# Vector-engine prologue reordered: second half of the time-encoding angles and the key-mask preparation moved to later steps of the warm-up pass

A Trainium2 kernel in raw Bass, reviewed for correctness before it was run.

## The reference

~~~python
import numpy as np
import jax
import jax.numpy as jnp
def _softmax(x, axis=-1):
    return jax.nn.softmax(x, axis=axis)
def _gelu(x):
    return jax.nn.gelu(x, approximate=True)
def _silu(x):
    return jax.nn.silu(x)
def _sigmoid(x):
    return jax.nn.sigmoid(x)
def _layernorm(x, axis=-1, eps=1e-05):
    m = jnp.mean(x, axis=axis, keepdims=True)
    v = jnp.var(x, axis=axis, keepdims=True)
    return (x - m) / jnp.sqrt(v + eps)
def _scatter_add(tgt, idx, src, axis=0):
    return tgt.at[idx].add(src)
def _segment_sum(src, seg, n):
    return jax.ops.segment_sum(src, seg, n)
kernel_name = 'mk_lm_tower_d1_tok_ids512_r4_702f9e'
def setup_inputs(seed: int=0):
    np.random.seed(seed)
    _w = jnp.asarray
    def _rec_inputs():
        import jax
        import jax.numpy as jnp
        _rk = jax.random.key(seed)
        x = jax.random.randint(jax.random.fold_in(_rk, 1), (4, 512), 0, 32, jnp.int32)
        fside_BS_event_times = 49.562 + 29.0317 * jax.random.normal(jax.random.fold_in(_rk, 21), (4, 512), jnp.float32)
        mask_BS_i1_0 = jnp.where(jnp.ones((4, 512), dtype=bool), 1, 0).astype(jnp.int32)
        return (x, fside_BS_event_times, mask_BS_i1_0)
    x, fside_BS_event_times, mask_BS_i1_0 = _rec_inputs()
    def _L0_tok_setup():
        import jax, jax.numpy as jnp
        import numpy as np
        EPS = 1e-05
        NEG_INF = -1000000000.0
        def _layernorm(x, g, b):
            mu = x.mean(-1, keepdims=True)
            var = x.var(-1, keepdims=True)
            return (x - mu) / jnp.sqrt(var + EPS) * g + b
        def _time_encoding(t, d_model):
            i = jnp.arange(d_model)
            div_term = jnp.exp((2.0 * (i // 2)).astype(jnp.float32) * (-np.log(10000.0) / d_model))
            phase = t[..., None] * div_term
            return jnp.where(i % 2 == 0, jnp.sin(phase), jnp.cos(phase))
        key = jax.random.key(seed)
        B, S, D, H, L, V, PAD = (16, 256, 128, 4, 4, 32, 0)
        ks = jax.random.split(key, 12)
        event_times = jax.random.uniform(ks[0], (B, S), dtype=jnp.float32) * 100.0
        event_types = jax.random.randint(ks[1], (B, S), 0, V)
        non_pad_mask = jnp.ones((B, S), dtype=jnp.int32)
        type_emb = (jax.random.normal(ks[2], (V, D), dtype=jnp.float32) * 0.02).at[PAD].set(0.0)
        def w(k):
            return jax.random.normal(k, (H, L, D, D), dtype=jnp.float32) / np.sqrt(D)
        Wq, Wk, Wv, Wo = (w(ks[3]), w(ks[4]), w(ks[5]), w(ks[6]))
        zb = jnp.zeros((H, L, D), dtype=jnp.float32)
        return dict(event_types=event_types, event_times=event_times, non_pad_mask=non_pad_mask, type_emb=type_emb, Wq=Wq, bq=zb, Wk=Wk, bk=zb, Wv=Wv, bv=zb, Wo=Wo, bo=zb, ln_scale=jnp.ones((H, L, D), dtype=jnp.float32), ln_bias=zb, final_scale=jnp.ones((D,), dtype=jnp.float32), final_bias=jnp.zeros((D,), dtype=jnp.float32))
    _L0_tok_all = _L0_tok_setup()
    _L0_tok_in = {k: v for k, v in _L0_tok_all.items() if k in ('type_emb', 'Wq', 'bq', 'Wk', 'bk', 'Wv', 'bv', 'Wo', 'bo', 'ln_scale', 'ln_bias', 'final_scale', 'final_bias')}
    del _L0_tok_all
    def _L0_attn_setup():
        import jax, jax.numpy as jnp
        import numpy as np
        key = jax.random.key(seed)
        x = jax.random.normal(key, (4, 1024, 128), dtype=jnp.float32)
        return {'x': x}
    _L0_attn_all = _L0_attn_setup()
    _L0_attn_in = {k: v for k, v in _L0_attn_all.items() if k in ()}
    del _L0_attn_all
    def _L0_ffn_setup():
        import jax, jax.numpy as jnp
        import numpy as np
        CAPACITY_FACTOR = 1.2
        key = jax.random.key(seed)
        k1, k2, k3 = jax.random.split(key, 3)
        B, S, D, E = (8, 1024, 128, 16)
        x = jax.random.normal(k1, (B, S, D), dtype=jnp.float32)
        switch_w = jax.random.normal(k2, (E, D), dtype=jnp.float32) * 0.02
        switch_b = jnp.zeros((E,), dtype=jnp.float32)
        expert_w = jax.random.normal(k3, (E, D, D), dtype=jnp.float32) * 0.02
        expert_b = jnp.zeros((E, D), dtype=jnp.float32)
        return {'x': x, 'switch_w': switch_w, 'switch_b': switch_b, 'expert_w': expert_w, 'expert_b': expert_b}
    _L0_ffn_all = _L0_ffn_setup()
    _L0_ffn_in = {k: v for k, v in _L0_ffn_all.items() if k in ('switch_w', 'switch_b', 'expert_w', 'expert_b')}
    del _L0_ffn_all
    return {'x': x, 'fside_BS_event_times': fside_BS_event_times, 'mask_BS_i1_0': mask_BS_i1_0, 'L0_tok_type_emb': _L0_tok_in['type_emb'], 'L0_tok_Wq': _L0_tok_in['Wq'], 'L0_tok_bq': _L0_tok_in['bq'], 'L0_tok_Wk': _L0_tok_in['Wk'], 'L0_tok_bk': _L0_tok_in['bk'], 'L0_tok_Wv': _L0_tok_in['Wv'], 'L0_tok_bv': _L0_tok_in['bv'], 'L0_tok_Wo': _L0_tok_in['Wo'], 'L0_tok_bo': _L0_tok_in['bo'], 'L0_tok_ln_scale': _L0_tok_in['ln_scale'], 'L0_tok_ln_bias': _L0_tok_in['ln_bias'], 'L0_tok_final_scale': _L0_tok_in['final_scale'], 'L0_tok_final_bias': _L0_tok_in['final_bias'], 'L0_ffn_switch_w': _L0_ffn_in['switch_w'], 'L0_ffn_switch_b': _L0_ffn_in['switch_b'], 'L0_ffn_expert_w': _L0_ffn_in['expert_w'], 'L0_ffn_expert_b': _L0_ffn_in['expert_b']}
def reference(x, fside_BS_event_times, mask_BS_i1_0, L0_tok_type_emb, L0_tok_Wq, L0_tok_bq, L0_tok_Wk, L0_tok_bk, L0_tok_Wv, L0_tok_bv, L0_tok_Wo, L0_tok_bo, L0_tok_ln_scale, L0_tok_ln_bias, L0_tok_final_scale, L0_tok_final_bias, L0_ffn_switch_w, L0_ffn_switch_b, L0_ffn_expert_w, L0_ffn_expert_b):
    import jax
    import jax.numpy as jnp
    def _L0_tok_ref(event_types, event_times, non_pad_mask, type_emb, Wq, bq, Wk, bk, Wv, bv, Wo, bo, ln_scale, ln_bias, final_scale, final_bias):
        import jax, jax.numpy as jnp
        import numpy as np
        EPS = 1e-05
        NEG_INF = -1000000000.0
        def _layernorm(x, g, b):
            mu = x.mean(-1, keepdims=True)
            var = x.var(-1, keepdims=True)
            return (x - mu) / jnp.sqrt(var + EPS) * g + b
        def _time_encoding(t, d_model):
            i = jnp.arange(d_model)
            div_term = jnp.exp((2.0 * (i // 2)).astype(jnp.float32) * (-np.log(10000.0) / d_model))
            phase = t[..., None] * div_term
            return jnp.where(i % 2 == 0, jnp.sin(phase), jnp.cos(phase))
        D = type_emb.shape[1]
        L = Wq.shape[1]
        enc_input = _time_encoding(event_times, D) + type_emb[event_types]
        mask3 = non_pad_mask[:, None, :]
        scale = 1.0 / np.sqrt(D)
        def run_head(hp):
            wq, bq_, wk, bk_, wv, bv_, wo, bo_, g, b = hp
            x = enc_input
            for l in range(L):
                xn = _layernorm(x, g[l], b[l])
                q = xn @ wq[l] + bq_[l]
                k = xn @ wk[l] + bk_[l]
                v = xn @ wv[l] + bv_[l]
                scores = jnp.einsum('bqd,bkd->bqk', q, k) * scale
                scores = jnp.where(mask3 == 0, NEG_INF, scores)
                a = jax.nn.softmax(scores, axis=-1)
                o = jnp.einsum('bqk,bkd->bqd', a, v) @ wo[l] + bo_[l]
                x = x + o
            return x
        heads = jax.vmap(run_head)((Wq, bq, Wk, bk, Wv, bv, Wo, bo, ln_scale, ln_bias))
        return _layernorm(heads.mean(0), final_scale, final_bias)
    def _L0_attn_ref(x):
        import jax, jax.numpy as jnp
        import numpy as np
        raw_weights = jnp.einsum('btk,bsk->bts', x, x)
        weights = jax.nn.softmax(raw_weights, axis=2)
        y = jnp.einsum('bts,bsk->btk', weights, x)
        return y
    def _L0_ffn_ref(x, switch_w, switch_b, expert_w, expert_b):
        import jax, jax.numpy as jnp
        import numpy as np
        CAPACITY_FACTOR = 1.2
        B, S, D = x.shape
        E = switch_w.shape[0]
        N = B * S
        xf = x.reshape(N, D)
        logits = xf @ switch_w.T + switch_b
        probs = jax.nn.softmax(logits, axis=-1)
        route_probs = jnp.max(probs, axis=-1)
        routes = jnp.argmax(probs, axis=-1)
        oh = jax.nn.one_hot(routes, E, dtype=jnp.int32)
        pos = jnp.take_along_axis(jnp.cumsum(oh, axis=0), routes[:, None], axis=1)[:, 0] - 1
        capacity = int(CAPACITY_FACTOR * N / E)
        keep = pos < capacity
        buf = jnp.zeros((E, capacity, D), dtype=xf.dtype).at[routes, pos].set(xf)
        y = jnp.einsum('ecd,efd->ecf', buf, expert_w) + expert_b[:, None, :]
        gathered = y[routes, jnp.minimum(pos, capacity - 1)]
        out = jnp.where(keep[:, None], gathered, xf) * route_probs[:, None]
        return out.reshape(B, S, D)
    h = _L0_tok_ref(x, fside_BS_event_times, mask_BS_i1_0, L0_tok_type_emb, L0_tok_Wq, L0_tok_bq, L0_tok_Wk, L0_tok_bk, L0_tok_Wv, L0_tok_bv, L0_tok_Wo, L0_tok_bo, L0_tok_ln_scale, L0_tok_ln_bias, L0_tok_final_scale, L0_tok_final_bias)
    h = h + _L0_attn_ref(_layernorm(h, axis=-1))
    h = h + _L0_ffn_ref(_layernorm(h, axis=-1), L0_ffn_switch_w, L0_ffn_switch_b, L0_ffn_expert_w, L0_ffn_expert_b)
    return h
_drawn_inputs = setup_inputs
def setup_inputs(seed=0):
    import zlib
    import numpy as np
    out = dict(_drawn_inputs(seed))
    spreads = {'L0_tok_bq': (0.0, 0.421),
     'L0_tok_bk': (0.0, 0.8),
     'L0_tok_bv': (0.0, 0.1),
     'L0_tok_bo': (0.0, 0.1),
     'L0_tok_ln_scale': (1.0, 0.2),
     'L0_tok_ln_bias': (0.0, 0.1),
     'L0_tok_final_scale': (1.0, 0.2),
     'L0_tok_final_bias': (0.0, 0.1),
     'L0_ffn_switch_b': (0.0, 0.367),
     'L0_ffn_expert_b': (0.0, 0.8)}
    factors = {'L0_tok_type_emb': 4.087, 'L0_ffn_switch_w': 3.946, 'L0_ffn_expert_w': 8.0}
    for name, (base, spread) in spreads.items():
        noise = np.random.default_rng([zlib.crc32(name.encode()), seed]).standard_normal(out[name].shape)
        drawn = base * np.exp(spread * noise) if base else spread * noise
        out[name] = jnp.asarray(drawn.astype(out[name].dtype))
    for name, factor in factors.items():
        out[name] = (out[name] * factor).astype(out[name].dtype)
    return out
~~~

## The kernel before

This version passed the check below.

Parts that the change does not touch are left out, as marked.

~~~python
from contextlib import ExitStack
import numpy as np
import concourse.bass as bass
from concourse import mybir
F32 = mybir.dt.float32
F32R = mybir.dt.float32r
BF16 = mybir.dt.bfloat16
I32 = mybir.dt.int32
U32 = mybir.dt.uint32
ALU = mybir.AluOpType
ACT = mybir.ActivationFunctionType
AX = mybir.AxisListType
P = 128
B, S = 4, 512
NC = S // P
NT = B * NC
H, L, V, E = 4, 4, 32, 16
NG = H * L
NU = NG * B
CAP = int(1.2 * B * S / E)
EPS = 1e-5
NEG = -1e9
SCALE = 1.0 / np.sqrt(P)
BIG = 1.5 * 2.0 ** 23
TWO_PI = 2.0 * np.pi
# ... lines 26 to 28 left out
PI_MAX = 3.1415925
NORMS = [(0, "heads"), (0, "y"), (1, "heads"), (1, "y"), (2, "heads"), (2, "y"), (3, "heads"), (0, "x3"),
         (3, "y"), (1, "x3"), (2, "x3"), (3, "x3")]
TURNS = [(0, "y"), (1, "y"), (2, "y"), (0, "x3"), (3, "y"), (1, "x3"), (2, "x3"), (3, "x3")]
ROW_BQ, ROW_BK, ROW_BV, ROW_LNB, ROW_LNS, ROW_EB, ROW_SW, ROW_END = 0, 16, 32, 48, 64, 80, 96, 112
C_ID, C_IOTA, C_DIV, C_FOLD, C_TRI, C_END = 0, 128, 145, 209, 337, 465
# ... lines 35 to 47 left out
def tower(nc, ids, times, mask, type_emb, Wq, bq, Wk, bk, Wv, bv, Wo, bo, ln_scale, ln_bias,
          final_scale, final_bias, switch_w, switch_b, expert_w, expert_b, const, out):
    with ExitStack() as ctx:
        def sb(name, shape, dt=F32):
            return ctx.enter_context(nc.sbuf_tensor(name, shape, dt))
        def sem(name):
            return ctx.enter_context(nc.semaphore(name))
        bank = [ctx.enter_context(nc.psum_tensor(f"bank{i}", [P, 512], F32)) for i in range(8)]
        SC = bank[0:2]
        SA = bank[2:4]
        TB = bank[4]
        XB = bank[5]
        OB = [t[:, 0:258].rearrange("p (c d) -> p c d", c=2) for t in bank[6:8]]
        EW = [XB, XB, bank[2], bank[3]]
        EMB = [bank[i] for i in (1, 2, 6, 7)]
        LOGIT = TB[:, 0:NC * E].rearrange("p (c e) -> p c e", e=E)
        CUM = TB[:, 0:NC * E].rearrange("p (c e) -> p c e", e=E)
        K = sb("K", [P, C_END])
# ... lines 66 to 92 left out
        X = sb("X", [P, H, B, S])
# ... lines 94 to 145 left out
        rows_ready, cols_turned, cols_ready = map(sem, "rows_ready cols_turned cols_ready".split())
        onehot_ready, emb_ready, angle_ready, turns_ready, wave_ready = map(
            sem, "onehot_ready emb_ready angle_ready turns_ready wave_ready".split())
        x_ready, some_ready, mask_ready, setup = map(
            sem, "x_ready some_ready mask_ready setup".split())
# ... lines 151 to 172 left out
        def unit(g, j, ahead):
            gg, b = g + (j + ahead) // B, (j + ahead) % B
            if isinstance(gg, int) and not 0 <= gg < NG:
                return None
            return gg, b, gg * B + b
        def next_pair(g):
            return None if isinstance(g, int) and not 0 <= g < NG - 1 else g + 1
        def last_pair(g):
            return isinstance(g, int) and g == NG - 1
        def at_least(eng, s, n):
            if not isinstance(n, int) or n > 0:
                eng.wait_ge(s, n)
        def apart(eng, s, n):
            at_least(eng, s, n)
            if not isinstance(n, int):
                eng.sem_inc(passed, 1)
        def run_steps(step):
# ... lines 190 to 210 left out
        def _(sp):
# ... lines 212 to 226 left out
            def step(g, j):
                gw = next_pair(g)
                if j == 0 and gw is not None:
                    load_pair(gw)
                if isinstance(g, int) and g == -1 and j == 0:
                    sp.dma_start(ew[:, :, :], expert_w.rearrange("e f d -> f e d")).then_inc(ld_tail, 16)
                    sp.dma_start(fin_s[:, :], final_scale.unsqueeze(0).to_broadcast([P, P])).then_inc(ld_tail, 16)
                    sp.dma_start(fin_b[:, :], final_bias.unsqueeze(0).to_broadcast([P, P])).then_inc(ld_tail, 16)
                if isinstance(g, int) and g == -1:
                    sp.wait_ge(x_ready, j + 1)
                    sp.dma_start(X[:, 1:H, j, :], X[:, 0:1, j, :].to_broadcast([P, H - 1, S])).then_inc(x_copied[j], 16)
# ... lines 238 to 245 left out
        def _(pe):
# ... lines 247 to 269 left out
            def times_values(u, kc):
                g, b, n = u
                at_least(pe, exp_done, NC * n + kc + 1)
                if kc == 0:
                    at_least(pe, x_updated, n)
                    if isinstance(g, int) and n == 0:
                        pe.wait_ge(x_ready, B)
                for c in range(NC):
# ... lines 278 to 281 left out
            def rough_scores(u, c):
                g, b, n = u
                if c == 0:
                    at_least(pe, th_ready, n + 1)
                    if isinstance(g, int) and n == 0:
                        pe.wait_ge(x_ready, 2)
                at_least(pe, max_ready, NC * n + c - 1)
# ... lines 289 to 341 left out
            def step(g, j):
# ... lines 343 to 347 left out
                if nxt: rough_scores(nxt, 0)
                if j == 2 and gw is not None or isinstance(g, int) and (g, j) == (-1, 2):
                    at_least(pe, w_ready, g + 2)
                if last_pair(g) and j >= 2: turn_experts(2 * j - 4)
# ... lines 352 to 477 left out
        def _(act):
# ... lines 479 to 506 left out
            def step(g, j):
                now, nxt, nxt2 = (unit(g, j, a) for a in (0, 1, 2))
                gw = next_pair(g)
                if isinstance(g, int) and (g, j) == (-1, 3):
                    waves(2)
                    waves(3)
                if j == 2 and gw is not None:
                    copy_fold_2(gw)
                if isinstance(g, int) and (g, j) == (0, 0):
                    act.wait_ge(mask_ready, 1)
                if now: exps(now, 0)
                if last_pair(g) and j >= 2: experts_high(2 * j - 4)
                if nxt2:
                    at_least(act, zt_ready, nxt2[2] + 1)
                    act.copy(zh[nxt2[1]][:, :], XB[:, :]).then_inc(zhi_ready, 1)
                    act.copy(zT[nxt2[1]][:, :], XB[:, :]).then_inc(zt_copied, 1)
                if now: exps(now, 1)
                if j == 1 and gw is not None:
                    copy_fold_1(gw)
                if now: exps(now, 2)
                if nxt:
                    at_least(act, inj_ready, nxt[2] + 1)
                    act.activation(th[nxt[1] % 2][0:1, :], TB[0:1, :], ACT.Identity,
                                   scale=some_key[0:1, nxt[1]:nxt[1] + 1]).then_inc(row_ready, 1)
                if last_pair(g) and j >= 2: experts_high(2 * j - 3)
                if nxt2:
                    at_least(act, v_ready, nxt2[2] + 1)
                    act.copy(val[nxt2[1]][:, :, 0:P], XB[:, :].rearrange("p (c d) -> p c d", c=NC)).then_inc(v_copied, 1)
                if now: exps(now, 3)
                if nxt2:
                    if isinstance(g, int) and nxt2[2] == 0:
                        act.wait_ge(some_ready, 1)
                    at_least(act, t_ready, nxt2[2] + 1)
                    act.activation(th[nxt2[1] % 2][:, :], TB[:, :], ACT.Identity,
                                   scale=some_key[:, nxt2[1]:nxt2[1] + 1]).then_inc(th_ready, 1)
            def experts_high(q):
                act.wait_ge(ew_turned, q + 1)
                act.copy(eh[:, 4 * q:4 * q + 4, :], EW[q][:, :].rearrange("p (k d) -> p k d", k=4)).then_inc(ew_high, 1)
            copy_fold_1(0)
            waves(0)
            waves(1)
            copy_fold_2(0)
            run_steps(step)(act)
            def turned_copy(b, i):
                act.wait_ge(turned, i + 1)
                act.copy(zT[b][:, :], XB[:, :]).then_inc(turned_copied, 1)
            def attention_exps(b):
                for kc in range(NC):
                    act.wait_ge(tail_sc, NC * b + kc + 1)
                    if b:
                        act.wait_ge(tail_av, NC * (b - 1) + kc + 1)
                    act.activation(prob[kc][:, :], SC[kc % 2][:, :], ACT.Exp).then_inc(tail_exp, 1)
                    if b == B - 1 and kc == 1:
                        group_rows(0)
                    if kc == 2 and b < B - 1:
                        turned_copy(b + 1, TURNS.index((b + 1, "y")))
            def route_exps(b):
                js = slice(b * NC, (b + 1) * NC)
                act.wait_ge(lshift_ready, b + 1)
                act.activation(lexp[:, js, :], lexp[:, js, :], ACT.Exp).then_inc(lexp_ready, 1)
            def group_rows(j):
                if j < NT:
                    act.wait_ge(group_ready, j // NC + 1)
                    for a in range(4):
                        ins = act.activation(xg[j % 2][:, a, :], x3[:, j, :], ACT.Identity, scale=group[:, j, a:a + 1])
                    ins.then_inc(xg_ready, 1)
            def high_rows(j):
                act.wait_ge(grouped, j + 1)
                if j >= 2:
                    act.wait_ge(expert_out, j - 1)
                act.copy(th[j % 2][:, :], SA[j % 2][:, :]).then_inc(grouped_high, 1)
            turned_copy(0, 0)
            attention_exps(0)
            attention_exps(1)
            turned_copy(0, TURNS.index((0, "x3")))
            attention_exps(2)
            route_exps(0)
            turned_copy(1, TURNS.index((1, "x3")))
            attention_exps(3)
            high_rows(0)
            group_rows(1)
            route_exps(1)
            turned_copy(2, TURNS.index((2, "x3")))
            for j in range(NT):
                if j:
                    high_rows(j)
                group_rows(j + 2)
                if j == 3: route_exps(2)
                if j == 4: turned_copy(3, TURNS.index((3, "x3")))
                if j == 7: route_exps(3)
        @block.vector
        def _(dve):
            count = [0]
            def then(ins):
                count[0] += 1
                ins.then_inc(chain, 1)
                dve.wait_ge(chain, count[0])
            for t in z + [x3]:
                dve.memset(t[:, :, 0:1], 1.0)
            for t in val:
                dve.memset(t[:, :, P:P + 1], 1.0)
            dve.memset(half_pi[:, :], float(np.pi / 2))
            dve.memset(half[:, :], -0.5)
            dve.memset(eps_in[:, :], EPS)
            dve.memset(eps_sum[:, :], H * H * EPS)
            dve.memset(ones[:, :], 1.0)
            dve.wait_ge(ld_times, 32)
            dve.tensor_scalar(mask_rows[:, :], mask_i[:, :], 0, NEG, ALU.is_equal, ALU.mult).then_inc(mask_rows_ready, 1)
            dve.wait_ge(ld_rows, 16 * 8)
            sw_rows = rows[ROW_SW:ROW_SW + E, :]
            then(dve.tensor_scalar(sw_rows[:, 1:P], sw_rows[:, 1:P], sw_rows[:, 0:1], None, ALU.subtract))
            dve.tensor_copy(sw_rows[:, 0:1], sw_b[ROW_SW:ROW_SW + E, :]).then_inc(rows_ready, 1)
            dve.wait_ge(ld_const, 16)
            dve.wait_ge(ld_ids, 32)
            dve.tensor_scalar(onehot[:, :], ids_b[:, :], K[0:V, C_IOTA + E:C_IOTA + E + 1], None,
                              ALU.is_equal).then_inc(onehot_ready, 1)
            dve.tensor_copy(tri[:, :], K[:, C_TRI:C_TRI + P])
            dve.tensor_scalar(negident[:, :], ident, -1.0, None, ALU.mult).then_inc(setup, 1)
            def some_keys():
                then(dve.tensor_reduce(masked_all[:, :], key_mask[:, :, :], AX.X, ALU.max))
                dve.tensor_scalar(some_key[:, :], masked_all[:, :], 0.0, None, ALU.is_equal).then_inc(some_ready, 1)
            def masks():
                dve.wait_ge(some_ready, 1)
                for b in range(B):
                    dve.tensor_scalar(key_mask[:, b, :], key_mask[:, b, :], some_key[:, b:b + 1], None, ALU.mult)
                dve.tensor_tensor(key_bias[:, :].rearrange("p (b c) -> p b c", b=B),
                                  mask_cols[:, :].rearrange("p (b c) -> p b c", b=B),
                                  some_key[:, :].unsqueeze(2).to_broadcast([P, B, NC]), ALU.mult).then_inc(mask_ready, 1)
            def encode_angles(b):
                a, k = angle[:, b * NC:(b + 2) * NC, :], turns[:, b * NC:(b + 2) * NC, :]
                for part in (PI1, PI2, PI3):
                    then(dve.scalar_tensor_tensor(out=a, in0=k, scalar=-part, in1=a, op0=ALU.mult, op1=ALU.add))
                then(dve.tensor_scalar(a, a, PI_MAX, -PI_MAX, ALU.min, ALU.max))
                dve.scalar_tensor_tensor(out=k, in0=a, scalar=-1.0, in1=a, op0=ALU.mult, op1=ALU.max).then_inc(angle_ready, 1)
            dve.wait_ge(times_ready, 1)
            encode_turns(dve, then, 0)
            encode_angles(0)
            dve.wait_ge(ld_mask, 16)
            then(dve.tensor_scalar(key_mask[:, :, :].rearrange("p b s -> p (b s)"), mask_b[:, :], 0, NEG,
                                   ALU.is_equal, ALU.mult))
            def low_weights(gw):
                at_least(dve, w2_copied, 2 * (gw + 1))
                dve.scalar_tensor_tensor(out=g_lo[:, :], in0=XB[:, 0:P], scalar=float(SCALE), in1=g_hi[:, :].bitcast(F32),
                                         op0=ALU.mult, op1=ALU.subtract)
                dve.tensor_tensor(wvo[0:1, :], wvo[0:1, :], bo_row[:, :], ALU.add).then_inc(w_ready, 1)
            def maxima(u, c):
                g, b, n = u
                if c == 0:
                    apart(dve, inj_ready, n)
                apart(dve, sa_ready, NC * n + c + 1)
                sa = SA[c % 2][:, :]
                dve.tensor_tensor_reduce(out=sa, in0=sa, in1=key_mask[:, b, :], scale=1.0, scalar=-3e38,
                                         op0=ALU.add, op1=ALU.max, accum_out=mcol[:, c:c + 1]).then_inc(max_ready, 1)
            def row_stats(x, n, i):
                for c in range(NC):
                    ins = dve.bn_stats(stats[i][:, c, :], x[:, c * P:(c + 1) * P])
                ins.then_inc(stats_ready, 1)
                apart(dve, rstd_ready, n - 1)
                apart(dve, stats_ready, n + 1)
                for c in range(NC):
                    ins = dve.bn_aggr(mv[i][:, c, :], stats[i][:, c, :])
                ins.then_inc(mv_ready, 1)
            def step(g, j):
                last, now, nxt, nxt2, nxt3, nxt4 = (unit(g, j, a) for a in (-1, 0, 1, 2, 3, 4))
                gw = next_pair(g)
                if j == 2 and gw is not None:
                    low_weights(gw)
                if nxt: maxima(nxt, 0)
                if last_pair(g) and j == 2: experts_low(0)
                if nxt: maxima(nxt, 1)
                if nxt: maxima(nxt, 2)
                if nxt: maxima(nxt, 3)
                if last:
                    g_, b_, n_ = last
                    at_least(dve, av_done, NC * (n_ + 1))
                    dve.reciprocal(rsum[:, 0:2], OB[0][:, :, P])
                    dve.reciprocal(rsum[:, 2:4], OB[1][:, :, P]).then_inc(rsum_ready, 1)
                    at_least(dve, rsum_ready, n_ + 1)
                    if last_pair(g_):
                        dve.wait_ge(summed, (H - 1) * (b_ + 1))
                    for c in range(NC):
                        xs = h0[:, b_, c * P:(c + 1) * P] if last_pair(g_) else X[:, g_ % H, b_, c * P:(c + 1) * P]
                        ins = dve.scalar_tensor_tensor(out=xs, in0=OB[c // 2][:, c % 2, 0:P], scalar=rsum[:, c:c + 1],
                                                       in1=xs, op0=ALU.mult, op1=ALU.add)
                    ins.then_inc(x_updated, 1)
                if last_pair(g) and j == 2: experts_low(1)
                if nxt2:
                    at_least(dve, zt_copied, nxt2[2] + 1)
                    dve.tensor_tensor(zl[nxt2[1]][:, :], zT[nxt2[1]][:, :], zh[nxt2[1]][:, :].bitcast(F32),
                                      ALU.subtract).then_inc(zlo_ready, 1)
                if nxt:
                    at_least(dve, row_ready, nxt[2] + 1)
                    t = nxt[1] % 2
                    dve.scalar_tensor_tensor(out=tl[t][:, :], in0=TB[:, :], scalar=some_key[:, nxt[1]:nxt[1] + 1],
                                             in1=th[t][:, :].bitcast(F32), op0=ALU.mult, op1=ALU.subtract).then_inc(tl_ready, 1)
                if nxt3:
                    at_least(dve, rstd_ready, nxt3[2] + 1)
                    at_least(dve, zt_ready, nxt3[2] - 1)
                    for c in range(NC):
                        ins = dve.tensor_scalar(z[nxt3[1] % 2][:, c, 1:P], X[:, nxt3[0] % H, nxt3[1], c * P + 1:(c + 1) * P],
                                                mv[nxt3[1] % 2][:, c, 0:1], rstd[nxt3[1] % 2][:, c:c + 1],
                                                ALU.subtract, ALU.mult)
                    ins.then_inc(z_ready, 1)
                if isinstance(g, int) and g == -1:
                    dve.wait_ge(wave_ready, j + 1)
                    dve.wait_ge(emb_ready, j + 1)
                    dve.tensor_tensor(X[:, 0, j, :], wave[:, j, :], EMB[j][:, :], ALU.add).then_inc(x_ready, 1)
                    dve.wait_ge(x_ready, j + 1)
                if isinstance(g, int) and g == 0:
                    dve.wait_ge(x_copied[j], 16)
                if nxt4:
                    row_stats(X[:, nxt4[0] % H, nxt4[1], :], nxt4[2], nxt4[1] % 2)
                if isinstance(g, int) and (g, j) == (-1, 0):
                    some_keys()
                    low_weights(0)
                if isinstance(g, int) and (g, j) == (-1, 1):
                    dve.wait_ge(turns_ready, 1)
                    encode_angles(2)
                    masks()
                if last_pair(g) and j == 1:
                    heads_norm(0)
                if last_pair(g) and j == 2:
                    encoder_output(0)
                    heads_norm(1)
                if last_pair(g) and j == 3:
                    attention_input(0)
                    encoder_output(1)
                    heads_norm(2)
            def experts_low(q):
                dve.wait_ge(ew_high, q + 1)
                dve.tensor_tensor(el[:, 4 * q:4 * q + 4, :], EW[q][:, :].rearrange("p (k d) -> p k d", k=4),
                                  eh[:, 4 * q:4 * q + 4, :].bitcast(F32), ALU.subtract).then_inc(ew_ready, 1)
            def stats_of(b, what, x):
                i = NORMS.index((b, what))
                row_stats(x, NU + i, i % 2)
            def factors(b, what):
                i = NORMS.index((b, what))
                dve.wait_ge(rstd_ready, NU + i + 1)
                return mv[i % 2][:, :, 0], mv[i % 2][:, :, 1], rstd[i % 2]
            def normalised(out_, x, mean, factor, c):
                return dve.tensor_scalar(out_, x, mean[:, c:c + 1], factor[:, c:c + 1], ALU.subtract, ALU.mult)
            def heads_norm(b):
                dve.wait_ge(x_updated, NU - B + b + 1)
                stats_of(b, "heads", h0[:, b, :])
            def encoder_output(b):
                h3 = h0[:, b, :].rearrange("p (c d) -> p c d", c=NC)
                dve.wait_ge(ld_tail, 48)
                mean, _, factor = factors(b, "heads")
                for c in range(NC):
                    ins = normalised(h3[:, c, :], h3[:, c, :], mean, factor, c)
                then(ins)
                then(dve.tensor_tensor(h3, h3, fin_s[:, :].unsqueeze(1).to_broadcast([P, NC, P]), ALU.mult))
                then(dve.tensor_tensor(h3, h3, fin_b[:, :].unsqueeze(1).to_broadcast([P, NC, P]), ALU.add))
                stats_of(b, "y", h0[:, b, :])
            def attention_input(b):
                h3 = h0[:, b, :].rearrange("p (c d) -> p c d", c=NC)
                mean, variance, factor = factors(b, "y")
                then(dve.tensor_tensor(negsq[:, :], variance, factor[:, :], ALU.mult))
                then(dve.scalar_tensor_tensor(out=negsq[:, :], in0=negsq[:, :], scalar=-float(P), in1=factor[:, :],
                                              op0=ALU.mult, op1=ALU.mult))
                for c in range(NC):
                    normalised(val[b][:, c, 0:P], h3[:, c, :], mean, factor, c)
                dve.tensor_tensor(square[:, b, :, :], ident.unsqueeze(1).to_broadcast([P, NC, P]),
                                  negsq[:, :].unsqueeze(2).to_broadcast([P, NC, P]), ALU.mult).then_inc(y_ready, 1)
            run_steps(step)(dve)
            def attended(b):
                dve.wait_ge(tail_av, NC * (b + 1))
                dve.reciprocal(rsum[:, 0:2], OB[0][:, :, P])
                then(dve.reciprocal(rsum[:, 2:4], OB[1][:, :, P]))
                for c in range(NC):
                    ins = dve.scalar_tensor_tensor(out=h1[:, b * NC + c, :], in0=OB[c // 2][:, c % 2, 0:P], scalar=rsum[:, c:c + 1],
                                                   in1=h0[:, b, c * P:(c + 1) * P], op0=ALU.mult, op1=ALU.add)
                ins.then_inc(h1_ready, 1)
                dve.wait_ge(h1_ready, b + 1)
                stats_of(b, "x3", h1[:, b * NC:(b + 1) * NC, :].rearrange("p c d -> p (c d)"))
            def experts_input(b):
                js = slice(b * NC, (b + 1) * NC)
                mean, _, factor = factors(b, "x3")
                for c in range(NC):
                    j = b * NC + c
                    normalised(x3[:, j, 1:P], h1[:, j, 1:P], mean, factor, c)
                then(dve.tensor_tensor(x3_0[:, js], h1[:, js, 0], mean, ALU.subtract))
                dve.tensor_tensor(x3_0[:, js], x3_0[:, js], factor[:, :], ALU.mult).then_inc(x3_ready, 1)
            def route(b):
                js = slice(b * NC, (b + 1) * NC)
                dve.wait_ge(logit_ready, b + 1)
                then(dve.tensor_copy(logit[:, js, :], LOGIT))
                for c in range(NC):
                    ins = dve.max(top8[:, b * NC + c, :], logit[:, b * NC + c, :])
                then(ins)
                dve.tensor_tensor(lexp[:, js, :], logit[:, js, :], top8[:, js, 0:1].to_broadcast([P, NC, E]),
                                  ALU.subtract).then_inc(lshift_ready, 1)
                for c in range(NC):
                    ins = dve.max_index(idx8[:, b * NC + c, :], top8[:, b * NC + c, :], logit[:, b * NC + c, :])
                then(ins)
                dve.tensor_tensor(route1[:, js, :], K[:, C_IOTA:C_IOTA + E].unsqueeze(1).to_broadcast([P, NC, E]),
                                  idx8[:, js, 0:1].to_broadcast([P, NC, E]), ALU.is_equal).then_inc(routed, 1)
            def choose(b):
                js = slice(b * NC, (b + 1) * NC)
                dve.wait_ge(lexp_ready, b + 1)
                dve.tensor_reduce(lsum[:, js], lexp[:, js, :], AX.X, ALU.add)
                dve.wait_ge(cum_ready, b + 1)
                then(dve.scalar_tensor_tensor(out=gate[:, js, :], in0=CUM, scalar=float(CAP) + 0.5, in1=route1[:, js, :],
                                              op0=ALU.is_le, op1=ALU.mult))
                dve.tensor_reduce(group[:, js, :], gate[:, js, :].rearrange("p c (a i) -> p c a i", i=4), AX.X,
                                  ALU.add).then_inc(group_ready, 1)
                dve.tensor_reduce(member[:, js, :], gate[:, js, :].rearrange("p c (a i) -> p c i a", i=4), AX.X, ALU.add)
                then(dve.reciprocal(rprob[:, js], lsum[:, js]))
                dve.wait_ge(group_ready, b + 1)
                dve.tensor_reduce(drop[:, js], group[:, js, :], AX.X, ALU.add)
                then(dve.tensor_tensor(member[:, js, :], member[:, js, :], rprob[:, js].unsqueeze(2).to_broadcast([P, NC, 4]),
                                       ALU.mult))
                then(dve.tensor_scalar(drop[:, js], drop[:, js], -1.0, 1.0, ALU.mult, ALU.add))
                then(dve.tensor_tensor(drop[:, js], drop[:, js], rprob[:, js], ALU.mult))
                then(dve.scalar_tensor_tensor(out=x3_0[:, js], in0=x3_0[:, js], scalar=-1.0, in1=drop[:, js],
                                              op0=ALU.add, op1=ALU.mult))
                then(dve.tensor_tensor(h1[:, js, 0], h1[:, js, 0], x3_0[:, js], ALU.add))
            def grouped_low(j):
                dve.wait_ge(grouped_high, j + 1)
                dve.tensor_tensor(tl[j % 2][:, :], SA[j % 2][:, :], th[j % 2][:, :].bitcast(F32),
                                  ALU.subtract).then_inc(grouped_ready, 1)
            def add_experts(j):
                a = acc[j % 2][:, :]
                then(dve.scalar_tensor_tensor(out=a, in0=x3[:, j, :], scalar=drop[:, j:j + 1], in1=h1[:, j, :],
                                              op0=ALU.mult, op1=ALU.add))
                dve.wait_ge(expert_out, j + 1)
                if j >= 2:
                    dve.wait_ge(stored[j % 2], 16 * (j // 2))
                for i in range(4):
                    ins = dve.scalar_tensor_tensor(out=a if i < 3 else acc_out[j % 2][:, :], in0=SC[j % 2][:, i * P:(i + 1) * P],
                                                   scalar=member[:, j, i:i + 1], in1=a, op0=ALU.mult, op1=ALU.add)
                    if i < 3:
                        then(ins)
                ins.then_inc(acc_ready, 1)
            attention_input(1)
            encoder_output(2)
            heads_norm(3)
            attention_input(2)
            attended(0)
            encoder_output(3)
            experts_input(0)
            attention_input(3)
            experts_low(2)
            attended(1)
            experts_low(3)
            experts_input(1)
            route(0)
            attended(2)
            choose(0)
            experts_input(2)
            route(1)
            grouped_low(0)
            attended(3)
            choose(1)
            for j in range(NT):
                if j:
                    grouped_low(j)
                if j == 1: experts_input(3)
                if j == 3: route(2)
                if j == 5: choose(2)
                if j == 7: route(3)
                if j == 9: choose(3)
                if j: add_experts(j - 1)
            add_experts(NT - 1)
        @block.gpsimd
        def _(pool):
            steps = [0]
            def pool_then(ins):
                steps[0] += 1
                ins.then_inc(pool_chain, 1)
                pool.wait_ge(pool_chain, steps[0])
            def fold_matrix(gw):
                pool.tensor_copy(lncol[:, 0:1], cols[:, bass.ds(ROW_LNS + gw, 1)])
                pool.tensor_copy(lncol[:, 1:2], cols[:, bass.ds(ROW_LNB + gw, 1)]).then_inc(lncol_ready, 1)
                apart(pool, w1_ready, gw)
                apart(pool, lncol_ready, gw + 1)
                pool.tensor_scalar(fold_t[:, 1:P], K[:, C_FOLD + 1:C_FOLD + P], lncol[:, 0:1], None, ALU.mult)
                pool.tensor_copy(fold_t[:, 0:1], lncol[:, 1:2]).then_inc(fold_ready, 1)
            def normaliser(n, i, eps):
                at_least(pool, mv_ready, n + 1)
                pool.tensor_tensor(veps[i][:, :], mv[i][:, :, 1], eps[:, :], ALU.add).then_inc(veps_ready, 1)
                at_least(pool, veps_ready, n + 1)
                at_least(pool, z_ready, n - 1)
                pool.tensor_tensor(rstd[i][:, :], veps[i][:, :], half[:, :], ALU.pow).then_inc(rstd_ready, 1)
            def weight_biases(gw):
                pool.tensor_copy(bias3[:, :], cols[:, 0:3 * NG].rearrange("p (k g) -> p g k", k=3)[:, bass.ds(gw, 1), :]
                                 .rearrange("p o k -> p (o k)")).then_inc(bias3_ready, 1)
                at_least(pool, bias3_ready, gw + 1)
                at_least(pool, w1_copied, gw + 1)
                pool.tensor_tensor(w_til[:, :, 0], w_til[:, :, 0], bias3[:, :], ALU.add).then_inc(w_til_ready, 1)
            def head_sums(b):
                pool.wait_ge(x_updated, (NG - 2) * B + b + 1)
                for h in range(1, H):
                    pool.tensor_tensor(h0[:, b, :], X[:, 0, b, :] if h == 1 else h0[:, b, :], X[:, h, b, :],
                                       ALU.add).then_inc(summed, 1)
                    if h < H - 1:
                        pool.wait_ge(summed, (H - 1) * b + h)
            def step(g, j):
                nxt4 = unit(g, j, 4)
                gw = next_pair(g)
                if j == 0 and gw is not None:
                    fold_matrix(gw)
                if j == 1 and gw is not None:
                    weight_biases(gw)
                if last_pair(g):
                    head_sums(j)
                if nxt4:
                    normaliser(nxt4[2], nxt4[1] % 2, eps_in)
                if isinstance(g, int) and g == 0:
                    q = slice(4 * j, 4 * j + 4)
                    if j == 0:
                        pool.wait_ge(ld_tail, 48)
                    pool.tensor_tensor(ew[:, q, 1:P], ew[:, q, 1:P], ew[:, q, 0:1].to_broadcast([P, 4, P - 1]),
                                       ALU.subtract).then_inc(ew_sub, 1)
                    pool.wait_ge(ew_sub, j + 1)
                    pool.tensor_copy(ew[:, q, 0], cols[:, ROW_EB + 4 * j:ROW_EB + 4 * j + 4]).then_inc(ew_folded, 1)
            pool.wait_ge(setup, 1)
            pool.wait_ge(cols_ready, 1)
# ... lines 925 to 927 left out
            encode_turns(pool, pool_then, 2)
            pool.sem_inc(turns_ready, 1)
            run_steps(step)(pool)
            for n, (b, what) in enumerate(NORMS, NU):
# ... lines 932 to 936 left out
_INS = ["x", "fside_BS_event_times", "mask_BS_i1_0", "L0_tok_type_emb", "L0_tok_Wq", "L0_tok_bq", "L0_tok_Wk",
# ... lines 938 to 940 left out
def kernel(**inputs):
# ... lines 942 to 945 left out
    for name in _INS:
        a = np.ascontiguousarray(inputs[name])
        arrays[f"in_{name}"] = a
        args.append(nc.dram_tensor(f"in_{name}", a.shape, mybir.dt.from_np(a.dtype), kind="ExternalInput").ap())
    const = shape_constants()
    arrays["in_const"] = const
    args.append(nc.dram_tensor("in_const", const.shape, F32, kind="ExternalInput").ap())
    args.append(nc.dram_tensor("out_h", (B, S, P), F32, kind="ExternalOutput").ap())
# ... lines 954 to 957 left out
~~~

## The change

The change shortens the vector engine's path to the first tower units in the warm-up pass (g = -1). Angle reduction for sequences 2 and 3 moves to step 2, just before the engine would stall on `wave_ready`, because the scalar engine only runs `waves(2)` and `waves(3)` at step 3. The `some_keys()` reduction moves from step 0 to step 1 and `masks()` from step 1 to step 2, each nearer to its first consumer. The first layer norms and folded weights can then be issued earlier, with the arithmetic unchanged.

~~~diff
--- before.py
+++ after.py
@@ -706,8 +706,11 @@
                         ins = dve.tensor_scalar(z[nxt3[1] % 2][:, c, 1:P], X[:, nxt3[0] % H, nxt3[1], c * P + 1:(c + 1) * P],
                                                 mv[nxt3[1] % 2][:, c, 0:1], rstd[nxt3[1] % 2][:, c:c + 1],
                                                 ALU.subtract, ALU.mult)
                     ins.then_inc(z_ready, 1)
+                if isinstance(g, int) and (g, j) == (-1, 2):
+                    dve.wait_ge(turns_ready, 1)
+                    encode_angles(2)
                 if isinstance(g, int) and g == -1:
                     dve.wait_ge(wave_ready, j + 1)
                     dve.wait_ge(emb_ready, j + 1)
                     dve.tensor_tensor(X[:, 0, j, :], wave[:, j, :], EMB[j][:, :], ALU.add).then_inc(x_ready, 1)
@@ -716,13 +719,12 @@
                     dve.wait_ge(x_copied[j], 16)
                 if nxt4:
                     row_stats(X[:, nxt4[0] % H, nxt4[1], :], nxt4[2], nxt4[1] % 2)
                 if isinstance(g, int) and (g, j) == (-1, 0):
-                    some_keys()
                     low_weights(0)
                 if isinstance(g, int) and (g, j) == (-1, 1):
-                    dve.wait_ge(turns_ready, 1)
-                    encode_angles(2)
+                    some_keys()
+                if isinstance(g, int) and (g, j) == (-1, 2):
                     masks()
                 if last_pair(g) and j == 1:
                     heads_norm(0)
                 if last_pair(g) and j == 2:
~~~

## The check

The check is the build for the chip, then a run in the instruction-level simulator with its race detector on. The run must end, and the outputs must be finite and agree with the reference within bounds. The ways it can end:

A. it passes
B. a data race: two accesses to the same memory (SBUF, PSUM or DRAM) that nothing orders, a PSUM bank conflict among them
C. a semaphore race: a wait that different increments can meet, or an increment or clear that is not ordered with a wait and can change what the wait sees
D. deadlock or hang: instructions wait on each other for ever, whether the build finds the cycle, the simulator stops, or the run times out
E. NaN or inf turns up in an output or on the way
F. wrong values: finite, but they differ from the reference by more than the check allows
G. a read of memory that was never written or still holds another tile's data, or an access out of bounds
H. the build refuses the kernel: no space, an operand or instruction that the hardware rules do not allow, or a check of the builder such as low-precision accumulation
I. the chip stops the program with an error

## The review, before the run

The change only delays vector-engine work. Every producer that preceded a moved block still precedes it, so the risk lies with the consumers and with waits that used to fall between the two.

**Deadlock, angles.**
- `encode_angles(2)` now runs in DVE step (-1,2), before `dve.wait_ge(wave_ready, j + 1)` with value 3.
- The third `wave_ready` comes from `waves(2)` in ACT step (-1,3), so the angles must precede that wait, and they do.
- `turns_ready` is raised by Pool before its `run_steps`, so that wait is already satisfied.
- ACT step (-1,2) needs `zt_ready`, `v_ready`, `t_ready` and `some_ready` at 1. DVE supplies z in step (-1,1), and `zlo_ready` in step (-1,2) ahead of the angles. No cycle is visible.

**some_keys.** `some_ready` is raised at the end of DVE step (-1,1). ACT first waits on it in step (-1,2), where `nxt2[2] == 0`. DVE step (-1,1) needs `wave_ready` 2, from the ACT preamble, `emb_ready` 2, from the PE preamble, and `rstd_ready` 1, from Pool's step (-1,0). `masks()` has its own `dve.wait_ge(some_ready, 1)`. Safe.

**low_weights(0).** It no longer follows `some_keys()`, but it shares no data with it and has its own `w2_copied` wait. Safe.

**key_bias.** ACT waits `mask_ready` 1 at (0,0), before the first `exps`. Safe.

**Counts.** `angle_ready` still reaches 2, and `some_ready` and `mask_ready` still reach 1. No semaphore gains an increment or loses one.

**key_mask, the place that deserves the least trust.**
- The writer is `masks()`: four in-place `tensor_scalar` ops on `key_mask[:, b, :]`, then the `key_bias` op that raises `mask_ready`. DVE never waits on `mask_ready`.
- The reader is `maxima`, through `in1=key_mask[:, b, :]`, also on DVE.
- Program order on DVE is not enough. The Trainium skill's VectorE page says the drain between ops does not make a same-engine read-after-write safe.
- The kernel acts on that throughout: `then` waits on `chain`, row statistics follow `dve.wait_ge(x_ready, j + 1)`, and the reciprocals are followed by a wait on `rsum_ready`.

Before the change, `masks()` ended step (-1,1). Step (-1,2) then issued the X add with `.then_inc(x_ready, 1)` and waited for `x_ready` 3. That wait, on a later DVE instruction's completion, also covered the mask writes. `row_stats` added a `stats_ready` wait. The first `maxima` came in step (-1,3), after both.

Now `masks()` is the last work of step (-1,2), after that X add, that wait and `row_stats`. In step (-1,3):
- `last` is None and `gw` is None, so nothing precedes the maxima.
- `nxt` = unit(-1,3,1) = (0,0,0), so `maxima(nxt, 0)` runs first.
- `apart(dve, inj_ready, 0)` emits no wait, because n is the integer 0.
- `apart(dve, sa_ready, 1)` waits for PE's first rough scores. The waits shown there are `th_ready` 1 and `x_ready` 2.
- `th_ready` 1 comes from ACT step (-1,2), which depends on `some_ready` and not on `mask_ready`. `x_ready` 2 was raised in DVE step (-1,1).

So nothing visible orders the `key_mask[:, 0, :]` write before `tensor_tensor_reduce` reads it. PE cannot wait on a DVE instruction issued after this maxima without deadlocking. Only `mask_ready` could help, and ACT (0,0) is its only visible waiter.

A wait on `mask_ready` in DVE before `maxima` would close the gap. So would returning `masks()` to a point before the step-2 X add.

**Numerics.** Values are unchanged if the engine executes in order. A stale read on silicon would only use the mask before its `some_key` multiplication. The race detector is what should object. The remaining doubt is whether it treats four intervening DVE ops as enough ordering; the waits throughout this kernel suggest it does not.

**Shapes, space and uninitialised reads.** No shape, slice or allocation changes, and `key_mask` was initialised in the preamble.

A 13%, B 80%, C 1%, D 3%, E 0.5%, F 1%, G 1%, H 0.3%, I 0.2%.
Forecast: B.

## The result

The version failed with a data race.

~~~text
RaceCondition: Single-core race (core 0)
READ(key_mask) without proper synchronization with prior op WRITE(key_mask) which is DVE instruction #73, but this READ is only synchronized with DVE instructions through #68.
Prior Instruction I-2405 : DVE TensorScalarPtr wait:S[some_ready]>=1 out=[dt.float32@key_mask_set:[[2048, 128], [1, 512]]] in=[dt.float32@key_mask_set:[[2048, 128], [1, 512]], dt.float32@some_key_set:[[4, 128], [1, 1]]] op0=AluOpType.mult reverse0=False op1=AluOpType.bypass reverse1=False apply_transpose=False is_tensor_scalar_addr=False is_scalar_tensor_tensor=False is_tensor_tensor_scan=False negate_second_output=False 
Current Instruction I-2411 : DVE TENSOR_TENSOR_REDUCE_ADD_MAX wait:S[sa_ready]>=1 out=[dt.float32@bank2_set:[[512, 128], [1, 512]], dt.bfloat16@mcol_set:[[4, 128], [1, 1]]] in=[dt.float32@bank2_set:[[512, 128], [1, 512]], dt.float32@key_mask_set:[[2048, 128], [1, 512]], -300000000000000000000000000000000000000, 1] isa_opcode=174 verify=True op_name=TENSOR_TENSOR_REDUCE_ADD_MAX rd1_en=True subdim=0 shape=CustomDveShape.TTSS imm2=0.0 row=1 perf_max=0 stateful=False 
~~~

## The repair

A later version passed the same check. Against the failing version:

~~~diff
--- before.py
+++ after.py
@@ -665,18 +665,20 @@
                 apart(dve, stats_ready, n + 1)
                 for c in range(NC):
                     ins = dve.bn_aggr(mv[i][:, c, :], stats[i][:, c, :])
                 ins.then_inc(mv_ready, 1)
             def step(g, j):
                 last, now, nxt, nxt2, nxt3, nxt4 = (unit(g, j, a) for a in (-1, 0, 1, 2, 3, 4))
                 gw = next_pair(g)
                 if j == 2 and gw is not None:
                     low_weights(gw)
+                if isinstance(g, int) and (g, j) == (-1, 3):
+                    dve.wait_ge(mask_ready, 1)
                 if nxt: maxima(nxt, 0)
                 if last_pair(g) and j == 2: experts_low(0)
                 if nxt: maxima(nxt, 1)
                 if nxt: maxima(nxt, 2)
                 if nxt: maxima(nxt, 3)
                 if last:
                     g_, b_, n_ = last
                     at_least(dve, av_done, NC * (n_ + 1))
                     dve.reciprocal(rsum[:, 0:2], OB[0][:, :, P])
~~~

## Why

The fault is an ordering lost when `masks()` moved on the vector engine. `masks()` rewrites the mask in place, one operation per sequence: `dve.tensor_scalar(key_mask[:, b, :], key_mask[:, b, :], some_key[:, b:b + 1], None, ALU.mult)`. `maxima` reads it through `in1=key_mask[:, b, :]`. Both run on DVE, and the checker does not accept program order on DVE as an ordering between such operations. It wants a wait that covers the writer, such as one on a semaphore that the writer, or a later DVE compute instruction, has raised, or an explicit drain.

**Before the change.** `masks()` closed step (-1,1). Step (-1,2) then issued the X add with `.then_inc(x_ready, 1)` and waited with `dve.wait_ge(x_ready, j + 1)`. That add came after the mask writes, so its completion covered them. The first `maxima` came one step later.

**After the change.** `masks()` is the last work of step (-1,2), behind the X add, its wait and `row_stats`. Counting back from the message:

- The prior instruction carries `wait:S[some_ready]>=1`. That wait heads `masks()`, so #73 is its first operation, b = 0.
- Directly before `masks()`, `row_stats` issues four `bn_aggr` operations: #69 to #72.
- Before those come four `bn_stats`: #65 to #68. The last of them raises `stats_ready`.
- `apart(dve, stats_ready, n + 1)` is therefore the wait in the step that reaches furthest into DVE work, and it reaches #68; the `some_ready` wait after it covers older DVE work, from step (-1,1). This is the message's "only synchronized with DVE instructions through #68".

In step (-1,3) nothing precedes `maxima` for unit (0,0,0). `apart(dve, inj_ready, n)` has n = 0 and emits no wait. `apart(dve, sa_ready, NC * n + c + 1)` waits for 1, which is the `wait:S[sa_ready]>=1` on the reading instruction. The `sa_ready` wait comes from PE and carries no later DVE progress. Of the five operations in `masks()`, only the last raises a semaphore, `mask_ready`. Its only printed waiter in the failing version is ACT at step (0,0), too late for this read.

**The repair.** At step (-1,3), before the first `maxima`, it adds `dve.wait_ge(mask_ready, 1)`. The increment sits on the `key_bias` operation, which DVE issues after the four mask writes. Waiting for it covers #73 and the three writes after it, so the later maxima on the other sequences are covered too. It cannot deadlock on itself, because the increment stands earlier in the same queue. `mask_ready` only needs to reach 1 for both waiters. This is a true ordering of writer before reader, so it cures the fault and does not merely silence the check.

All added lines belong to the cure. The other moves in the change, `encode_angles(2)` to step (-1,2) and `some_keys()` to step (-1,1), stay as they were in the version that passed, so they are not at fault.

**Not settled.** Only the first race is reported; whether the other three `maxima` of that unit would have been reported is not shown. Moving `masks()` between the `x_ready` wait and `row_stats` should also work, since `stats_ready` would then cover it (not run). No run shows a wrong value caused by the race.

## On a chip

Probably little harm here, though nothing was run on a chip. The Trainium skill's page "VectorE: DVE Perf Modes" reports stale same-engine reads between consecutive operations without a semaphore, and that one intervening operation removes them; four stand between the reported write and read. By the code, the input mask is all ones, so `some_key` is 1 and the multiplication leaves the mask equal; a stale read could matter only for a sequence whose keys are all masked.

## The review in hindsight

The review chose the right letter and the right pair of accesses. The deciding step was to ask which waits used to fall between writer and reader: it found that the step-2 X add and its `x_ready` wait had covered the mask writes, and that `masks()` now stands behind both that wait and `row_stats`. It then went through the waits ahead of the first `maxima` with numbers, including `inj_ready` with n = 0, and closed the last way out with "Only `mask_ready` could help, and ACT (0,0) is its only visible waiter." Its first suggested fix, a DVE wait on `mask_ready` before `maxima`, is the repair that passed.

One sentence is half of a step: "PE cannot wait on a DVE instruction issued after this maxima without deadlocking." It rules out cover through an instruction after the `maxima`, and no DVE operation stands between `masks()` and that read. The `mask_ready` sentence then deals with the operations of `masks()` itself. The doubt whether four intervening operations would satisfy the detector was fair, and the run answers it: they do not.

## What to carry to other kernels

When a block moves later in one engine's queue, list the waits it used to stand ahead of: a wait on a later instruction's semaphore may have been the only thing ordering its writes for a reader on the same engine. For the new place, find the self-waits before the reader and check whether one of them covers the moved writes. The race detector did not count intervening instructions as ordering. If the block already raises a semaphore on its last instruction, check whether a wait for it, at the right count, stands before the first reader; adding that wait was the repair here.
